# A change to a kernel

A Trainium2 kernel in raw Bass. Each change is traced through the code before it is run; then its result is given, and at the end why.

## The inputs

From the reference program:

~~~python
kernel_name = 'mk_dlrm_tower_d1_rec_r8_5b8383'
~~~

The reference program's inputs, by name, type and shape:

~~~text
r_dense_features: float32 [2048, 128]
ids: int32 [2048, 26]
tbl_0: float32 [125000, 128]
tbl_1: float32 [1000, 128]
tbl_2: float32 [1000, 128]
tbl_3: float32 [12500, 128]
tbl_4: float32 [12500, 128]
tbl_5: float32 [12500, 128]
tbl_6: float32 [12500, 128]
tbl_7: float32 [1250, 128]
tbl_8: float32 [12500, 128]
tbl_9: float32 [12500, 128]
tbl_10: float32 [1000, 128]
tbl_11: float32 [12500, 128]
tbl_12: float32 [1000, 128]
tbl_13: float32 [1250, 128]
tbl_14: float32 [12500, 128]
tbl_15: float32 [1000, 128]
tbl_16: float32 [12500, 128]
tbl_17: float32 [1000, 128]
tbl_18: float32 [1250, 128]
tbl_19: float32 [1250, 128]
tbl_20: float32 [1000, 128]
tbl_21: float32 [1000, 128]
tbl_22: float32 [1000, 128]
tbl_23: float32 [1000, 128]
tbl_24: float32 [1000, 128]
tbl_25: float32 [1000, 128]
W_top1: float32 [607, 512]
b_top1: float32 [512]
W_top2: float32 [512, 256]
b_top2: float32 [256]
W_top3: float32 [256, 1]
~~~

## The kernel

This version passes the check below.

~~~python
from contextlib import ExitStack
import concourse.bass as bass
from concourse import mybir
B = 2048
F = 26
D = 128
P = 128
Q = 4
JJ = P // Q
NT = B // P
TS = 2
NS = NT // TS
SB = TS * P
SJ = TS * JJ
V = F + 1
GC = F
GB = 4
CH = 2 * GB
NC = JJ // CH
CS = TS * NC
HC = CS // 2
N1, N2 = 512, 256
NPAIR = F + F * (F - 1) // 2
LOOKED = (20, 21, 22, 23, 24, 25, 2)
VS = 1000
NK = 8
PK = VS // NK
NO = 4
HK = NK // NO
NX = len(LOOKED)
HS = NO * NX
GATHERED = [[(3, 7)], [(7, 11)], [(11, 15)], [(15, 19)], [(0, 2), (19, 20)]]
NB = len(GATHERED)
BATCH = [[f for run in runs for f in range(*run)] for runs in GATHERED]
SLOT = {f: n for n, f in enumerate(f for b in BATCH for f in b)}
ITEMS = ([("lookup", None, x) for x in range(0, NX, 2)]
         + [("rows", t, k) for t in range(TS) for k in range(NB)])
NP = (NX + 1) // 2
COPIER = ["act"] * NP + ["dve", "act"] * NB
BANK = [m % 3 for m in range(len(ITEMS))]
TILE_READY = [NP + NB, len(ITEMS)]
fp32 = mybir.dt.float32
fp32r = mybir.dt.float32r
int32 = mybir.dt.int32
ALU = mybir.AluOpType
ACT = mybir.ActivationFunctionType
def copied_by(engine, m):
    return COPIER[:m].count(engine)
NZ = 3
ZR = 126
BLOCKS = []
for _chunk, _firsts in enumerate(((0, 12, 24), (3, 15, 18), (6, 9, 21))):
    _row = 0
    for _c in _firsts:
        BLOCKS.append((_c, min(3, GC - _c), _chunk, _row))
        _row += (F - _c) * min(3, GC - _c)
    assert _row <= ZR
def pair_rows():
    start = [D]
    for c in range(GC):
        start.append(start[-1] + F - c)
    rows = [[None] * P for _ in range(NZ)]
    for first, width, chunk, row in BLOCKS:
        for v in range(first + 1, V):
            for c in range(first, first + width):
                if c < v:
                    rows[chunk][row + (v - first - 1) * width + c - first] = start[c] + v - c - 1
    return rows
def build(nc, dense, ids, ids_steps, tables, w1, b1, w2, b2, w3, out):
    ctx = ExitStack()
    with ctx:
        def sb(name, shape, dt=fp32):
            return ctx.enter_context(nc.sbuf_tensor(name, shape, dt))
        def pb(name, shape):
            return ctx.enter_context(nc.psum_tensor(name, shape, fp32))
        def sem(name):
            return ctx.enter_context(nc.semaphore(name))
        ids_all = sb("ids_all", [P, NT, F], int32)
        ids_cur = sb("ids_cur", [P, TS, F], int32)
        ids_row = sb("ids_row", [P, NX, SB], int32)
        block_no = ids_row[:].bitcast(fp32)
        minus_row = sb("minus_row", [P, 1], int32)
        minus_rowf = sb("minus_rowf", [P, 1])
        tab_hi = sb("tab_hi", [P, NX, NK, D], fp32r)
        tab_lo = sb("tab_lo", [P, NX, NK, D], fp32r)
        onehot = sb("onehot", [P, NO, HK, SB], fp32r)
        early = sb("early", [P, (1 + NZ) * N1])
        dense_all = early[:].rearrange("p (n d) -> p n d", n=NT)
        w1raw = early[:].rearrange("p (c n) -> p c n", n=N1)
        dense_t = sb("dense_t", [P, Q, NT * JJ])
        rows = sb("rows", [P, TS, len(SLOT), D])
        vec_t = sb("vec_t", [P, TS, JJ, Q, 32])
        gram = sb("gram", [P, GC, Q, SJ])
        z_hi = sb("z_hi", [P, 1 + NZ, SB], fp32r)
        z_lo = sb("z_lo", [P, 1 + NZ, SB], fp32r)
        z = z_lo[:].bitcast(fp32)
        w1_hi = sb("w1_hi", [P, 1 + NZ, N1], fp32r)
        w1_lo = sb("w1_lo", [P, 1 + NZ, N1], fp32r)
        w2s = sb("w2s", [P, N1 // P, N2])
        w3s = sb("w3s", [P, N2 // P])
        b1s = sb("b1s", [P, N1 // P])
        b2s = sb("b2s", [P, N2 // P])
        h1 = sb("h1", [P, N1 // P, SB])
        h2 = sb("h2", [P, N2 // P, SB])
        w1second = h2[:].rearrange("p c s -> p (c s)")
        y = sb("y", [P, 2, NS])
        y_t = sb("y_t", [2 * NS, P])
        ident = sb("ident", [P, P])
        NSTAGE = GC * SB // (NK * D)
        staged = gram[:].rearrange("p c q j -> p (c q j)")[:, 0:NSTAGE * NK * D].rearrange(
            "p (n e) -> p n e", n=NSTAGE)
        ps_t = [pb(f"ps_t{i}", [P, 4, P]) for i in range(3)]
        ps_g = [pb(f"ps_g{i}", [P, 2, 512]) for i in range(2)]
        ps_h = pb("ps_h", [P, 2, SB])
        s_ids = sem("s_ids")
        s_dense = sem("s_dense")
        s_tab = [sem(f"s_tab{x}") for x in range(NX)]
        s_w = sem("s_w")
        s_zero = sem("s_zero")
        s_ident = sem("s_ident")
        s_rowno = sem("s_rowno")
        s_pad = sem("s_pad")
        s_hi = sem("s_hi")
        s_lo = sem("s_lo")
        s_w1 = sem("s_w1")
        s_w1sum = sem("s_w1sum")
        s_w1hi = sem("s_w1hi")
        s_w1lo = sem("s_w1lo")
        s_go = sem("s_go")
        s_sp = sem("s_sp")
        s_staged = sem("s_staged")
        s_idfirst = sem("s_idfirst")
        s_idrow = sem("s_idrow")
        s_blockfirst = sem("s_blockfirst")
        s_block = sem("s_block")
        s_oh = sem("s_oh")
        s_ohused = sem("s_ohused")
        s_gath = [[sem(f"s_gath{t}_{k}") for k in range(NB)] for t in range(TS)]
        s_dt = sem("s_dt")
        s_dcopy = sem("s_dcopy")
        s_dvec = sem("s_dvec")
        s_rows = sem("s_rows")
        s_copied = {"act": sem("s_vact"), "dve": sem("s_vdve")}
        s_gram = sem("s_gram")
        s_gact = sem("s_gact")
        s_gdve = sem("s_gdve")
        s_z = [sem(f"s_z{c}") for c in range(NZ)]
        s_zpool = [sem(f"s_zpool{c}") for c in range(NZ)]
        s_zhi = sem("s_zhi")
        s_zlo = sem("s_zlo")
        s_h1 = sem("s_h1")
        s_h1act = sem("s_h1act")
        s_h1dve = sem("s_h1dve")
        s_h2 = sem("s_h2")
        s_h2act = sem("s_h2act")
        s_y = sem("s_y")
        s_ycopy = sem("s_ycopy")
        s_yt = sem("s_yt")
        s_yready = sem("s_yready")
        s_out = sem("s_out")
        NI = len(ITEMS)
        ZMOVED = [16 * sum(b[2] == c for b in BLOCKS) for c in range(NZ)]
        WEIGHTS = 4
        def h_out(n):
            return ps_g[n // 2][:, n % 2, 0:SB]
        def dense_out(g):
            return ps_g[g // 2][:, g % 2, :].rearrange("p (n s) -> p n s", n=4)
        def pair_views(b):
            first, width, chunk, row = b
            n = F - first
            return (z[row:row + n * width, 1 + chunk, :],
                    gram[1 + first:V, first:first + width].rearrange("v c q j -> v c (q j)"))
        BY_POOL = BLOCKS[1::3]
        BY_SP = [b for b in BLOCKS if b not in BY_POOL]
        block = ctx.enter_context(nc.Block())
        @block.sync
        def _(sp):
            def load_ids(i):
                sp.dma_start(ids_row[:].rearrange("p x s -> p (x s)"),
                             ids_steps[i, :].partition_broadcast(P)).then_inc(s_idrow, 16)
            for x in range(NX):
                if x >= NSTAGE:
                    sp.wait_ge(s_lo, x - NSTAGE + 1)
                sp.dma_start(staged[0:PK, x % NSTAGE, :],
                             tables[LOOKED[x]].rearrange("(p k) d -> p (k d)", k=NK)).then_inc(s_tab[x], 16)
                if x == 0:
                    for lo, hi in ((0, 1), (1, NX)):
                        sp.dma_start(ids_row[:, lo:hi, :].rearrange("p x s -> p (x s)"),
                                     ids_steps[0, lo * SB:hi * SB].partition_broadcast(P)
                                     ).then_inc(s_idrow if lo else s_idfirst, 16)
                if x == NSTAGE - 1:
                    for q in range(Q):
                        sp.dma_start(dense_all[32 * q:32 * q + 32],
                                     dense.rearrange("(q n j) d -> q j n d", q=Q, j=JJ)[q]).then_inc(s_dense, 16)
            sp.dma_start(w2s[:], w2.rearrange("(c p) n -> p c n", p=P)).then_inc(s_w, 16)
            sp.wait_ge(s_dt, NT // 4)
            sp.dma_start(w1raw, w1[:, 0:1 + NZ, :]).then_inc(s_w1, 16)
            sp.dma_start(w1second, w1[:, 1 + NZ, :]).then_inc(s_w1, 16)
            def move_pairs(i, first=False, last=False):
                if not first:
                    sp.wait_ge(s_h1, i * 2)
                    sp.sem_inc(s_sp, 1)
                sp.wait_ge(s_gact, (i + 1) * HC)
                sp.wait_ge(s_gdve, (i + 1) * HC)
                for b in BY_SP if last else BLOCKS:
                    sp.dma_start(*pair_views(b)).then_inc(s_z[b[2]], 16)
            def step(i, first=False, last=False):
                if not last:
                    sp.wait_ge(s_oh, i * HS + HS)
                    sp.sem_inc(s_sp, 1)
                    load_ids(i + 1)
                move_pairs(i, first, last)
            step(0, first=True)
            with sp.Fori(1, NS - 1) as i:
                step(i)
            step(NS - 1, last=True)
            sp.wait_ge(s_yready, 1)
            for half in range(2):
                sp.dma_start(out.rearrange("(h q i s) o -> h i q (s o)", h=2, q=Q // 2, i=NS)[half],
                             y_t[half * NS:(half + 1) * NS].rearrange("i (q s) -> i q s", q=Q // 2)
                             ).then_inc(s_out, 16)
            sp.wait_ge(s_out, 16 * 2)
        @block.gpsimd
        def _(pool):
            nc.gpsimd.memset(ident[:], 0.0).then_inc(s_zero, 1)
            pool.wait_ge(s_zero, 1)
            nc.gpsimd.affine_select(out=ident[:], in_=ident[:], compare_op=ALU.not_equal, fill=1.0, base=0,
                                    pattern=[[-1, P]], channel_multiplier=1).then_inc(s_ident, 1)
            nc.gpsimd.iota(minus_row[:], pattern=[[0, 1]], base=0, channel_multiplier=-NK).then_inc(s_rowno, 1)
            with pool.Fori(0, NS) as i:
                for t in range(TS):
                    pool.wait_ge(s_staged, i * TS + t + 1)
                    pool.sem_inc(s_go, 1)
                    for k in range(NB):
                        for f in BATCH[k]:
                            pool.indirect_dma_start(
                                out=rows[:, t, SLOT[f], :], out_offset=None, in_=tables[f],
                                in_offset=bass.IndirectOffsetOnAxis(ap=ids_cur[:, t, f:f + 1], axis=0),
                            ).then_inc(s_gath[t][k], 16)
            pool.wait_ge(s_h1, 2 * (NS - 1))
            pool.wait_ge(s_gact, NS * HC)
            pool.wait_ge(s_gdve, NS * HC)
            for b in BY_POOL:
                pool.dma_start(*pair_views(b)).then_inc(s_zpool[b[2]], 16)
        @block.tensor
        def _(pe):
            pe.wait_ge(s_ident, 1)
            def transpose_dense():
                pe.wait_ge(s_dense, 16 * Q)
                for g in range(NT // 4):
                    for n in range(4):
                        last = nc.tensor.transpose(dense_out(g)[:, n, :], dense_all[:, 4 * g + n, :], ident[:])
                    last.then_inc(s_dt, 1)
            def bank_free(i, m, first):
                before = [n for n in range(m) if BANK[n] == BANK[m]]
                if before:
                    e, n = COPIER[before[-1]], before[-1]
                    pe.wait_ge(s_copied[e], i * copied_by(e, NI) + copied_by(e, n + 1))
                elif not first:
                    n = max(n for n in range(NI) if BANK[n] == BANK[m])
                    e = COPIER[n]
                    pe.wait_ge(s_copied[e], i * copied_by(e, NI) - copied_by(e, NI) + copied_by(e, n + 1))
            def transposes(i, t, first):
                for k in range(NB):
                    m = ITEMS.index(("rows", t, k))
                    batch = BATCH[k]
                    pe.wait_ge(s_gath[t][k], (i + 1) * (16 * len(batch)))
                    bank_free(i, m, first)
                    for n, f in enumerate(batch):
                        last = nc.tensor.transpose(ps_t[BANK[m]][:, n, :], rows[:, t, SLOT[f], :], ident[:])
                    last.then_inc(s_rows, 1)
            def lookups(i, first, pairs=range(0, NX, 2)):
                for x in pairs:
                    m = ITEMS.index(("lookup", None, x))
                    bank_free(i, m, first)
                    for n in range(min(2, NX - x)):
                        if first:
                            pe.wait_ge(s_hi, x + n + 1)
                            pe.wait_ge(s_lo, x + n + 1)
                        o = ps_t[BANK[m]][:, 2 * n:2 * n + 2, :]
                        for part in range(NO):
                            h = NO * (x + n) + part
                            pe.wait_ge(s_oh, i * HS + h + 1)
                            for k in range(HK):
                                b = part * HK + k
                                for tab in (tab_hi, tab_lo):
                                    last = nc.tensor.matmul(
                                        o, tab[0:PK, x + n, b, :], onehot[0:PK, part, k, :],
                                        start=(b == 0 and tab is tab_hi),
                                        stop=(b == NK - 1 and tab is tab_lo))
                            last.then_inc(s_ohused, 1)
            def gram_products(i, t, first):
                m = TILE_READY[t]
                for e in ("act", "dve"):
                    pe.wait_ge(s_copied[e], i * copied_by(e, NI) + copied_by(e, m))
                pe.wait_ge(s_dvec, i * TS + t + 1)
                if t == 0 and not first:
                    pe.wait_ge(s_h1act, i * 1)
                if first and t == 0:
                    pe.wait_ge(s_pad, 1)
                for c in range(NC):
                    g = NC * t + c
                    if g == 1 and not first:
                        pe.wait_ge(s_h1dve, i * 1)
                    if g >= 2 or not first:
                        pe.wait_ge(s_gdve if g % 2 else s_gact, i * HC + g // 2)
                    for n in range(CH):
                        jj = CH * c + n
                        last = nc.tensor.matmul(
                            ps_g[g % 2][:, n // GB, (n % GB) * Q * GC:(n % GB + 1) * Q * GC],
                            vec_t[:, t, jj].rearrange("p q v -> p (q v)"), vec_t[:, t, jj, :, 0:GC],
                            start=True, stop=True)
                    last.then_inc(s_gram, 1)
            def layer_one(i, last=False):
                if last:
                    pe.wait_ge(s_gact, NS * HC)
                    pe.wait_ge(s_gdve, NS * HC)
                for c in range(1 + NZ):
                    r = ZR if c else D
                    pe.wait_ge(s_zlo, i * (1 + NZ) + c + 1)
                    for n in range(N1 // P):
                        cols = slice(n * P, (n + 1) * P)
                        for w, x in ((w1_hi, z_hi), (w1_hi, z_lo), (w1_lo, z_hi)):
                            done = nc.tensor.matmul(h_out(n), w[0:r, c, cols], x[0:r, c, :],
                                                    start=(c == 0 and w is w1_hi and x is z_hi),
                                                    stop=(c == NZ and w is w1_lo))
                        if c == NZ and n % 2:
                            done.then_inc(s_h1, 1)
            def layer_two(i, first=False):
                pe.wait_ge(s_h1act, i + 1)
                pe.wait_ge(s_h1dve, i + 1)
                if not first:
                    pe.wait_ge(s_ycopy, i * 1)
                for n in range(N2 // P):
                    for c in range(N1 // P):
                        last = nc.tensor.matmul(ps_h[:, n, :], w2s[:, c, n * P:(n + 1) * P], h1[:, c, :],
                                                start=(c == 0), stop=(c == N1 // P - 1))
                last.then_inc(s_h2, 1)
            def layer_three(i):
                pe.wait_ge(s_h2act, i + 1)
                for half in range(2):
                    for c in range(N2 // P):
                        last = nc.tensor.matmul(ps_h[:, 0, half:half + 1], h2[:, c, half * P:(half + 1) * P],
                                                w3s[:, c:c + 1], start=(c == 0), stop=(c == N2 // P - 1))
                last.then_inc(s_y, 1)
            def step(i, second=False):
                lookups(i, False)
                transposes(i, 0, False)
                layer_one(i - 1)
                transposes(i, 1, False)
                gram_products(i, 0, False)
                layer_two(i - 1, first=second)
                gram_products(i, 1, False)
                layer_three(i - 1)
            lookups(0, True, range(0, 2, 2))
            transpose_dense()
            lookups(0, True, range(2, NX, 2))
            pe.wait_ge(s_dcopy, NT // 4)
            for t in range(TS):
                transposes(0, t, True)
                gram_products(0, t, True)
            pe.wait_ge(s_w, 16 * WEIGHTS)
            pe.wait_ge(s_w1lo, 1)
            step(1, second=True)
            with pe.Fori(2, NS) as i:
                step(i)
            layer_one(NS - 1, last=True)
            layer_two(NS - 1)
            layer_three(NS - 1)
            pe.wait_ge(s_ycopy, NS)
            nc.tensor.transpose(ps_t[0][0:2 * NS, 0, :], y[:].rearrange("p h i -> p (h i)"),
                                ident[:]).then_inc(s_yt, 1)
        def copy_gram(engine_copy, t, c, done):
            g = NC * t + c
            for q in range(Q):
                src = ps_g[g % 2][32 * q:32 * q + 32, :, 0:GB * Q * GC].rearrange(
                    "v b (n c) -> v b n c", n=GB)[:, :, :, GC * q:GC * (q + 1)].rearrange("v b n c -> v c b n")
                at = JJ * t + CH * c
                dst = gram[0:32, :, q, at:at + CH].rearrange("v c (b n) -> v c b n", b=2)
                last = engine_copy(dst, src)
            last.then_inc(done, 1)
        def item_views(m):
            kind, t, k = ITEMS[m]
            bank = ps_t[BANK[m]]
            if kind == "rows":
                at = 0
                for lo, hi in GATHERED[k]:
                    yield (vec_t[:, t, :, :, 1 + lo:1 + hi].rearrange("p j q f -> p f q j"),
                           bank[:, at:at + hi - lo, :].rearrange("p f (q j) -> p f q j", q=Q))
                    at += hi - lo
            else:
                f, n = LOOKED[k], min(2, NX - k)
                yield (vec_t[:].rearrange("p t j q v -> p (t j) q v")[:, :, :, 1 + f:1 + f + n].rearrange(
                           "p j q f -> p f q j"),
                       bank[:, 0:n * TS, :].rearrange("p (f h) s -> p f (h s)", f=n).rearrange(
                           "p f (q j) -> p f q j", q=Q))
        def copy_items(engine, eng, copy, i, kind, t, batches=range(NI)):
            for m in range(NI):
                if ITEMS[m][:2] == (kind, t) and COPIER[m] == engine and ITEMS[m][2] in batches:
                    if kind == "rows":
                        eng.wait_ge(s_rows, i * (TS * NB) + NB * t + ITEMS[m][2] + 1)
                    else:
                        eng.wait_ge(s_ohused, i * HS + NO * min(ITEMS[m][2] + 2, NX))
                    for views in item_views(m):
                        last = copy(*views)
                    last.then_inc(s_copied[engine], 1)
        @block.scalar
        def _(act):
            for q in range(Q):
                act.dma_start(ids_all[32 * q:32 * q + 32],
                              ids.rearrange("(q n j) f -> q j n f", q=Q, j=JJ)[q]).then_inc(s_ids, 16)
            act.dma_start(b1s[:], b1).then_inc(s_w, 16)
            act.dma_start(b2s[:], b2).then_inc(s_w, 16)
            act.dma_start(w3s[:], w3).then_inc(s_w, 16)
            act.wait_ge(s_rowno, 1)
            nc.scalar.copy(minus_rowf[:], minus_row[:]).then_inc(s_rowno, 1)
            act.wait_ge(s_rowno, 2)
            def split_high(x):
                act.wait_ge(s_tab[x], 16)
                nc.scalar.copy(tab_hi[0:PK, x].rearrange("p k d -> p (k d)"),
                               staged[0:PK, x % NSTAGE, :]).then_inc(s_hi, 1)
            def number_first(lo, hi):
                act.wait_ge(s_idrow if lo else s_idfirst, 16)
                nc.scalar.activation(block_no[0:PK, lo:hi], ids_row[0:PK, lo:hi], ACT.Identity,
                                     bias=minus_rowf[0:PK, 0:1]).then_inc(s_block if lo else s_blockfirst, 1)
            split_high(0)
            number_first(0, 1)
            split_high(1)
            number_first(1, NX)
            for x in range(2, NX):
                split_high(x)
                if x == 4:
                    for g in range(NT // 4):
                        act.wait_ge(s_dt, g + 1)
                        nc.scalar.copy(
                            dense_t[:, :, g * 4 * JJ:(g + 1) * 4 * JJ].rearrange("p q (n j) -> p n q j", n=4),
                            dense_out(g).rearrange("p n (q j) -> p n q j", q=Q)).then_inc(s_dcopy, 1)
            def number_blocks(i):
                act.wait_ge(s_idrow, i * 16 + 16)
                nc.scalar.activation(block_no[0:PK], ids_row[0:PK], ACT.Identity,
                                     bias=minus_rowf[0:PK, 0:1]).then_inc(s_block, 1)
            def copy_chunks(i, t):
                for c in range(0, NC, 2):
                    act.wait_ge(s_gram, i * CS + NC * t + c + 1)
                    copy_gram(nc.scalar.copy, t, c, s_gact)
            def relu_one(i):
                act.wait_ge(s_h1, i * 2 + 1)
                for n in range(2):
                    done = nc.scalar.activation(h1[:, n, :], h_out(n), ACT.Relu, bias=b1s[:, n:n + 1])
                done.then_inc(s_h1act, 1)
            def relu_two(i):
                act.wait_ge(s_h2, i + 1)
                for n in range(N2 // P):
                    last = nc.scalar.activation(h2[:, n, :], ps_h[:, n, :], ACT.Relu, bias=b2s[:, n:n + 1])
                last.then_inc(s_h2act, 1)
            def copy_y(i):
                act.wait_ge(s_y, i + 1)
                nc.scalar.copy(y[:, :, bass.ds(i, 1)].rearrange("p h i -> p (h i)"),
                               ps_h[:, 0, 0:2]).then_inc(s_ycopy, 1)
            def split_z(i, last=False):
                act.wait_ge(s_h1, i * 2)
                nc.scalar.copy(z_hi[:, 0, :].rearrange("p (q j) -> p q j", q=Q),
                               dense_t[:, :, bass.ds(i * SJ, SJ)]).then_inc(s_zhi, 1)
                for c in range(NZ):
                    if last:
                        act.wait_ge(s_z[c], (NS - 1) * ZMOVED[c] + 16 * sum(b[2] == c for b in BY_SP))
                        act.wait_ge(s_zpool[c], 16 * sum(b[2] == c for b in BY_POOL))
                    else:
                        act.wait_ge(s_z[c], (i + 1) * ZMOVED[c])
                    nc.scalar.copy(z_hi[0:ZR, 1 + c, :], z[0:ZR, 1 + c, :]).then_inc(s_zhi, 1)
            def step(i, last=False):
                copy_items("act", act, nc.scalar.copy, i, "lookup", None, range(NX - 1))
                split_z(i - 1)
                copy_items("act", act, nc.scalar.copy, i, "lookup", None, range(NX - 1, NX))
                copy_items("act", act, nc.scalar.copy, i, "rows", 0)
                relu_one(i - 1)
                copy_items("act", act, nc.scalar.copy, i, "rows", 1)
                if not last:
                    number_blocks(i + 1)
                copy_chunks(i, 0)
                relu_two(i - 1)
                copy_chunks(i, 1)
                copy_y(i - 1)
            copy_items("act", act, nc.scalar.copy, 0, "lookup", None)
            for t in range(TS):
                copy_items("act", act, nc.scalar.copy, 0, "rows", t)
                copy_chunks(0, t)
                if t == 0:
                    act.wait_ge(s_w1sum, 1)
                    nc.scalar.copy(w1_hi[:], w1raw).then_inc(s_w1hi, 1)
                    number_blocks(1)
            act.wait_ge(s_w, 16 * WEIGHTS)
            step(1)
            with act.Fori(2, NS - 1) as i:
                step(i)
            step(NS - 1, last=True)
            split_z(NS - 1, last=True)
            relu_one(NS - 1)
            relu_two(NS - 1)
            copy_y(NS - 1)
            act.wait_ge(s_yt, 1)
            nc.scalar.copy(y_t[:], ps_t[0][0:2 * NS, 0, :]).then_inc(s_yready, 1)
        @block.vector
        def _(dve):
            nc.vector.memset(vec_t[:, :, :, :, V:], 0.0).then_inc(s_pad, 1)
            nc.vector.memset(z[96:P, 1:, :], 0.0).then_inc(s_pad, 1)
            dve.wait_ge(s_ids, 16 * Q)
            for t in range(TS):
                nc.vector.tensor_copy(ids_cur[:, t, :], ids_all[:, t, :]).then_inc(s_staged, 1)
            def make_onehot(i, parts, first):
                for h in parts:
                    if first and h == 0:
                        dve.wait_ge(s_blockfirst, 1)
                    elif h == (NO if first else 0):
                        dve.wait_ge(s_block, i + 1)
                    if h >= NO or not first:
                        dve.wait_ge(s_ohused, i * HS + h - NO + 1)
                    for k in range(HK):
                        last = nc.vector.tensor_scalar(onehot[0:PK, h % NO, k, :], block_no[0:PK, h // NO, :],
                                                       float((h % NO) * HK + k), None, ALU.is_equal)
                    last.then_inc(s_oh, 1)
            def put_dense(i, t, first):
                if not first:
                    dve.wait_ge(s_gram, i * CS - CS + NC * (t + 1))
                nc.vector.tensor_copy(vec_t[:, t, :, :, 0].rearrange("p j q -> p q j"),
                                      dense_t[:, :, bass.ds(i * SJ + t * JJ, JJ)]).then_inc(s_dvec, 1)
            def stage_ids(i, t):
                dve.wait_ge(s_rows, i * (TS * NB) + NB * (t + 1))
                nc.vector.tensor_copy(ids_cur[:, t, :], ids_all[:, bass.ds(i * TS + TS + t, 1), :]
                                      .rearrange("p o f -> p (o f)")).then_inc(s_staged, 1)
            def copy_chunks(i, t):
                for c in range(1, NC, 2):
                    dve.wait_ge(s_gram, i * CS + NC * t + c + 1)
                    copy_gram(nc.vector.tensor_copy, t, c, s_gdve)
            def relu_one(i):
                dve.wait_ge(s_h1, i * 2 + 2)
                for n in range(2, 4):
                    done = nc.vector.tensor_scalar(h1[:, n, :], h_out(n), b1s[:, n:n + 1], 0.0,
                                                   ALU.add, ALU.max)
                done.then_inc(s_h1dve, 1)
            def split_z(i):
                dve.wait_ge(s_zhi, i * (1 + NZ) + 1)
                nc.vector.tensor_sub(z_lo[:, 0, :].rearrange("p (q j) -> p q j", q=Q),
                                     dense_t[:, :, bass.ds(i * SJ, SJ)],
                                     z_hi[:, 0, :].bitcast(fp32).rearrange("p (q j) -> p q j", q=Q)
                                     ).then_inc(s_zlo, 1)
                for c in range(1, 1 + NZ):
                    dve.wait_ge(s_zhi, i * (1 + NZ) + c + 1)
                    nc.vector.tensor_sub(z_lo[0:ZR, c, :], z[0:ZR, c, :],
                                         z_hi[0:ZR, c, :].bitcast(fp32)).then_inc(s_zlo, 1)
            def step(i, last=False):
                make_onehot(i, range(NO, HS), False)
                split_z(i - 1)
                for t in range(TS):
                    put_dense(i, t, False)
                for t in range(TS):
                    if t == 1:
                        relu_one(i - 1)
                    copy_items("dve", dve, nc.vector.tensor_copy, i, "rows", t)
                    if not last:
                        stage_ids(i, t)
                copy_chunks(i, 0)
                if not last:
                    make_onehot(i + 1, range(NO), False)
                copy_chunks(i, 1)
            def split_low(x):
                dve.wait_ge(s_hi, x + 1)
                nc.vector.tensor_sub(tab_lo[0:PK, x].rearrange("p k d -> p (k d)"),
                                     staged[0:PK, x % NSTAGE, :],
                                     tab_hi[0:PK, x].rearrange("p k d -> p (k d)").bitcast(fp32)).then_inc(s_lo, 1)
            split_low(0)
            make_onehot(0, range(NO), True)
            for x in range(1, NX):
                split_low(x)
                make_onehot(0, range(NO * x, NO * (x + 1)), True)
            dve.wait_ge(s_dcopy, NT // 4)
            for t in range(TS):
                put_dense(0, t, True)
            for t in range(TS):
                copy_items("dve", dve, nc.vector.tensor_copy, 0, "rows", t)
                stage_ids(0, t)
                copy_chunks(0, t)
                if t == 0:
                    dve.wait_ge(s_w1, 16 * 2)
                    nc.vector.tensor_add(w1raw[:, 0, :], w1raw[:, 0, :], w1second).then_inc(s_w1sum, 1)
                    dve.wait_ge(s_w1hi, 1)
                    nc.vector.tensor_sub(w1_lo[:], w1raw, w1_hi[:].bitcast(fp32)).then_inc(s_w1lo, 1)
                    make_onehot(1, range(NO), False)
            dve.wait_ge(s_w, 16 * WEIGHTS)
            with dve.Fori(1, NS - 1) as i:
                step(i)
            step(NS - 1, last=True)
            split_z(NS - 1)
            relu_one(NS - 1)
_TABLES = [f"tbl_{f}" for f in range(F)]
_INS = ["r_dense_features", "ids", *_TABLES, "b_top1", "W_top2", "b_top2", "W_top3"]
_COLUMNS = ["b_top1", "b_top2", "W_top3"]
def kernel(**inputs):
    import numpy as np
    import concourse.bacc as bacc
    from concourse.bass_utils import run_bass_kernel_spmd as run
    nc = bacc.Bacc("TRN2", target_bir_lowering=False, num_devices=1)
    arrays, a = {}, {}
    def give(name, x):
        x = np.ascontiguousarray(x)
        arrays[f"in_{name}"] = x
        a[name] = nc.dram_tensor(f"in_{name}", x.shape, mybir.dt.from_np(x.dtype), kind="ExternalInput").ap()
    for name in _INS:
        x = np.asarray(inputs[name])
        if name in _COLUMNS:
            x = x.reshape(-1, P).T
        give(name, x)
    w = np.asarray(inputs["W_top1"])
    zeros = np.zeros((1, N1), w.dtype)
    chunks = [w[0:D]] + [np.concatenate([zeros if r is None else w[r:r + 1] for r in rows]) for rows in pair_rows()]
    give("W_top1", np.stack(chunks + [w[D + NPAIR:]], axis=1))
    ids = np.asarray(inputs["ids"])[:, list(LOOKED)].reshape(Q, NS, SJ, NX)
    give("ids_steps", ids.transpose(1, 3, 0, 2).reshape(NS, NX * SB))
    out = nc.dram_tensor("out_y", (B, 1), fp32, kind="ExternalOutput").ap()
    build(nc, a["r_dense_features"], a["ids"], a["ids_steps"], [a[t] for t in _TABLES], a["W_top1"],
          a["b_top1"], a["W_top2"], a["b_top2"], a["W_top3"], out)
    r = run(nc, [arrays], core_ids=[0])
    return r.results[0]["out_y"]
~~~

## The check

Each version is built for the chip and then run in the instruction-level simulator with its race detector on. The run must end, and the outputs must be finite and agree with the reference within bounds. A version can fail by a data race, a semaphore race, a deadlock, NaN or inf, wrong values, a read of memory that it has not written, or a refusal by the build. The simulator fills memory that was never written with NaN and refuses most reads of bytes that still belong to an earlier tile.

## Change 1, to the kernel above

~~~diff
--- before.py
+++ after.py
@@ -66,7 +66,7 @@
                 if c < v:
                     rows[chunk][row + (v - first - 1) * width + c - first] = start[c] + v - c - 1
     return rows
-def build(nc, dense, ids, ids_steps, tables, w1, b1, w2, b2, w3, out):
+def build(nc, dense, ids, ids_steps, tables, w1, w2, b2, w3, out):
     ctx = ExitStack()
     with ctx:
         def sb(name, shape, dt=fp32):
@@ -87,6 +87,7 @@
         early = sb("early", [P, (1 + NZ) * N1])
         dense_all = early[:].rearrange("p (n d) -> p n d", n=NT)
         w1raw = early[:].rearrange("p (c n) -> p c n", n=N1)
+        h2 = early[:, 0:N2 // P * SB].rearrange("p (c s) -> p c s", s=SB)
         dense_t = sb("dense_t", [P, Q, NT * JJ])
         rows = sb("rows", [P, TS, len(SLOT), D])
         vec_t = sb("vec_t", [P, TS, JJ, Q, 32])
@@ -96,25 +97,26 @@
         z = z_lo[:].bitcast(fp32)
         w1_hi = sb("w1_hi", [P, 1 + NZ, N1], fp32r)
         w1_lo = sb("w1_lo", [P, 1 + NZ, N1], fp32r)
-        w2s = sb("w2s", [P, N1 // P, N2])
+        w2_hi = sb("w2_hi", [P, N1 // P, N2], fp32r)
+        w2_lo = sb("w2_lo", [P, N1 // P, N2], fp32r)
         w3s = sb("w3s", [P, N2 // P])
-        b1s = sb("b1s", [P, N1 // P])
         b2s = sb("b2s", [P, N2 // P])
-        h1 = sb("h1", [P, N1 // P, SB])
-        h2 = sb("h2", [P, N2 // P, SB])
-        w1second = h2[:].rearrange("p c s -> p (c s)")
+        h1_hi = sb("h1_hi", [P, N1 // P, SB], fp32r)
+        h1_lo = sb("h1_lo", [P, N1 // P, SB], fp32r)
         y = sb("y", [P, 2, NS])
         y_t = sb("y_t", [2 * NS, P])
         ident = sb("ident", [P, P])
-        NSTAGE = GC * SB // (NK * D)
-        staged = gram[:].rearrange("p c q j -> p (c q j)")[:, 0:NSTAGE * NK * D].rearrange(
-            "p (n e) -> p n e", n=NSTAGE)
+        NSTAGE = (GC * SB - N1) // (NK * D)
+        before = gram[:].rearrange("p c q j -> p (c q j)")
+        staged = before[:, 0:NSTAGE * NK * D].rearrange("p (n e) -> p n e", n=NSTAGE)
+        w1second = before[:, NSTAGE * NK * D:NSTAGE * NK * D + N1]
+        assert N1 // P * N2 == NK * D
         ps_t = [pb(f"ps_t{i}", [P, 4, P]) for i in range(3)]
         ps_g = [pb(f"ps_g{i}", [P, 2, 512]) for i in range(2)]
         ps_h = pb("ps_h", [P, 2, SB])
         s_ids = sem("s_ids")
         s_dense = sem("s_dense")
-        s_tab = [sem(f"s_tab{x}") for x in range(NX)]
+        s_tab = [sem(f"s_tab{x}") for x in range(NX + 1)]
         s_w = sem("s_w")
         s_zero = sem("s_zero")
         s_ident = sem("s_ident")
@@ -149,8 +151,8 @@
         s_zhi = sem("s_zhi")
         s_zlo = sem("s_zlo")
         s_h1 = sem("s_h1")
-        s_h1act = sem("s_h1act")
-        s_h1dve = sem("s_h1dve")
+        s_h1hi = sem("s_h1hi")
+        s_h1lo = sem("s_h1lo")
         s_h2 = sem("s_h2")
         s_h2act = sem("s_h2act")
         s_y = sem("s_y")
@@ -159,8 +161,9 @@
         s_yready = sem("s_yready")
         s_out = sem("s_out")
         NI = len(ITEMS)
+        H1C = N1 // P
         ZMOVED = [16 * sum(b[2] == c for b in BLOCKS) for c in range(NZ)]
-        WEIGHTS = 4
+        WEIGHTS = 2
         def h_out(n):
             return ps_g[n // 2][:, n % 2, 0:SB]
         def dense_out(g):
@@ -178,6 +181,7 @@
             def load_ids(i):
                 sp.dma_start(ids_row[:].rearrange("p x s -> p (x s)"),
                              ids_steps[i, :].partition_broadcast(P)).then_inc(s_idrow, 16)
+            sp.dma_start(ids_all[:].rearrange("p n f -> p (n f)"), ids).then_inc(s_ids, 16)
             for x in range(NX):
                 if x >= NSTAGE:
                     sp.wait_ge(s_lo, x - NSTAGE + 1)
@@ -188,17 +192,21 @@
                         sp.dma_start(ids_row[:, lo:hi, :].rearrange("p x s -> p (x s)"),
                                      ids_steps[0, lo * SB:hi * SB].partition_broadcast(P)
                                      ).then_inc(s_idrow if lo else s_idfirst, 16)
-                if x == NSTAGE - 1:
+                if x == 2:
                     for q in range(Q):
                         sp.dma_start(dense_all[32 * q:32 * q + 32],
                                      dense.rearrange("(q n j) d -> q j n d", q=Q, j=JJ)[q]).then_inc(s_dense, 16)
-            sp.dma_start(w2s[:], w2.rearrange("(c p) n -> p c n", p=P)).then_inc(s_w, 16)
+            sp.dma_start(b2s[:], b2).then_inc(s_w, 16)
+            sp.dma_start(w3s[:], w3).then_inc(s_w, 16)
+            sp.wait_ge(s_lo, NX - NSTAGE + 1)
+            sp.dma_start(staged[:, NX % NSTAGE, :].rearrange("p (c n) -> p c n", n=N2),
+                         w2.rearrange("(c p) n -> p c n", p=P)).then_inc(s_tab[NX], 16)
             sp.wait_ge(s_dt, NT // 4)
             sp.dma_start(w1raw, w1[:, 0:1 + NZ, :]).then_inc(s_w1, 16)
             sp.dma_start(w1second, w1[:, 1 + NZ, :]).then_inc(s_w1, 16)
             def move_pairs(i, first=False, last=False):
                 if not first:
-                    sp.wait_ge(s_h1, i * 2)
+                    sp.wait_ge(s_h1, i * H1C)
                     sp.sem_inc(s_sp, 1)
                 sp.wait_ge(s_gact, (i + 1) * HC)
                 sp.wait_ge(s_gdve, (i + 1) * HC)
@@ -237,7 +245,7 @@
                                 out=rows[:, t, SLOT[f], :], out_offset=None, in_=tables[f],
                                 in_offset=bass.IndirectOffsetOnAxis(ap=ids_cur[:, t, f:f + 1], axis=0),
                             ).then_inc(s_gath[t][k], 16)
-            pool.wait_ge(s_h1, 2 * (NS - 1))
+            pool.wait_ge(s_h1, H1C * (NS - 1))
             pool.wait_ge(s_gact, NS * HC)
             pool.wait_ge(s_gdve, NS * HC)
             for b in BY_POOL:
@@ -295,13 +303,13 @@
                     pe.wait_ge(s_copied[e], i * copied_by(e, NI) + copied_by(e, m))
                 pe.wait_ge(s_dvec, i * TS + t + 1)
                 if t == 0 and not first:
-                    pe.wait_ge(s_h1act, i * 1)
+                    pe.wait_ge(s_h1lo, i * H1C - H1C + H1C // 2)
                 if first and t == 0:
                     pe.wait_ge(s_pad, 1)
                 for c in range(NC):
                     g = NC * t + c
                     if g == 1 and not first:
-                        pe.wait_ge(s_h1dve, i * 1)
+                        pe.wait_ge(s_h1lo, i * H1C)
                     if g >= 2 or not first:
                         pe.wait_ge(s_gdve if g % 2 else s_gact, i * HC + g // 2)
                     for n in range(CH):
@@ -316,7 +324,7 @@
                     pe.wait_ge(s_gact, NS * HC)
                     pe.wait_ge(s_gdve, NS * HC)
                 for c in range(1 + NZ):
-                    r = ZR if c else D
+                    r = (D, ZR, ZR, ZR + 1)[c]
                     pe.wait_ge(s_zlo, i * (1 + NZ) + c + 1)
                     for n in range(N1 // P):
                         cols = slice(n * P, (n + 1) * P)
@@ -324,17 +332,20 @@
                             done = nc.tensor.matmul(h_out(n), w[0:r, c, cols], x[0:r, c, :],
                                                     start=(c == 0 and w is w1_hi and x is z_hi),
                                                     stop=(c == NZ and w is w1_lo))
-                        if c == NZ and n % 2:
+                        if c == NZ:
                             done.then_inc(s_h1, 1)
             def layer_two(i, first=False):
-                pe.wait_ge(s_h1act, i + 1)
-                pe.wait_ge(s_h1dve, i + 1)
                 if not first:
                     pe.wait_ge(s_ycopy, i * 1)
                 for n in range(N2 // P):
-                    for c in range(N1 // P):
-                        last = nc.tensor.matmul(ps_h[:, n, :], w2s[:, c, n * P:(n + 1) * P], h1[:, c, :],
-                                                start=(c == 0), stop=(c == N1 // P - 1))
+                    for c in range(H1C):
+                        if n == 0:
+                            pe.wait_ge(s_h1lo, i * H1C + c + 1)
+                        cols = slice(n * P, (n + 1) * P)
+                        for w, x in ((w2_hi, h1_hi), (w2_hi, h1_lo), (w2_lo, h1_hi)):
+                            last = nc.tensor.matmul(ps_h[:, n, :], w[:, c, cols], x[:, c, :],
+                                                    start=(c == 0 and w is w2_hi and x is h1_hi),
+                                                    stop=(c == H1C - 1 and w is w2_lo))
                 last.then_inc(s_h2, 1)
             def layer_three(i):
                 pe.wait_ge(s_h2act, i + 1)
@@ -359,6 +370,7 @@
             for t in range(TS):
                 transposes(0, t, True)
                 gram_products(0, t, True)
+            pe.wait_ge(s_lo, NX + 1)
             pe.wait_ge(s_w, 16 * WEIGHTS)
             pe.wait_ge(s_w1lo, 1)
             step(1, second=True)
@@ -406,12 +418,6 @@
                     last.then_inc(s_copied[engine], 1)
         @block.scalar
         def _(act):
-            for q in range(Q):
-                act.dma_start(ids_all[32 * q:32 * q + 32],
-                              ids.rearrange("(q n j) f -> q j n f", q=Q, j=JJ)[q]).then_inc(s_ids, 16)
-            act.dma_start(b1s[:], b1).then_inc(s_w, 16)
-            act.dma_start(b2s[:], b2).then_inc(s_w, 16)
-            act.dma_start(w3s[:], w3).then_inc(s_w, 16)
             act.wait_ge(s_rowno, 1)
             nc.scalar.copy(minus_rowf[:], minus_row[:]).then_inc(s_rowno, 1)
             act.wait_ge(s_rowno, 2)
@@ -435,6 +441,9 @@
                         nc.scalar.copy(
                             dense_t[:, :, g * 4 * JJ:(g + 1) * 4 * JJ].rearrange("p q (n j) -> p n q j", n=4),
                             dense_out(g).rearrange("p n (q j) -> p n q j", q=Q)).then_inc(s_dcopy, 1)
+            act.wait_ge(s_tab[NX], 16)
+            nc.scalar.copy(w2_hi[:].rearrange("p c n -> p (c n)"),
+                           staged[:, NX % NSTAGE, :]).then_inc(s_hi, 1)
             def number_blocks(i):
                 act.wait_ge(s_idrow, i * 16 + 16)
                 nc.scalar.activation(block_no[0:PK], ids_row[0:PK], ACT.Identity,
@@ -444,10 +453,9 @@
                     act.wait_ge(s_gram, i * CS + NC * t + c + 1)
                     copy_gram(nc.scalar.copy, t, c, s_gact)
             def relu_one(i):
-                act.wait_ge(s_h1, i * 2 + 1)
-                for n in range(2):
-                    done = nc.scalar.activation(h1[:, n, :], h_out(n), ACT.Relu, bias=b1s[:, n:n + 1])
-                done.then_inc(s_h1act, 1)
+                for n in range(H1C):
+                    act.wait_ge(s_h1, i * H1C + n + 1)
+                    nc.scalar.activation(h1_hi[:, n, :], h_out(n), ACT.Relu).then_inc(s_h1hi, 1)
             def relu_two(i):
                 act.wait_ge(s_h2, i + 1)
                 for n in range(N2 // P):
@@ -458,7 +466,7 @@
                 nc.scalar.copy(y[:, :, bass.ds(i, 1)].rearrange("p h i -> p (h i)"),
                                ps_h[:, 0, 0:2]).then_inc(s_ycopy, 1)
             def split_z(i, last=False):
-                act.wait_ge(s_h1, i * 2)
+                act.wait_ge(s_h1, i * H1C)
                 nc.scalar.copy(z_hi[:, 0, :].rearrange("p (q j) -> p q j", q=Q),
                                dense_t[:, :, bass.ds(i * SJ, SJ)]).then_inc(s_zhi, 1)
                 for c in range(NZ):
@@ -484,10 +492,11 @@
             copy_items("act", act, nc.scalar.copy, 0, "lookup", None)
             for t in range(TS):
                 copy_items("act", act, nc.scalar.copy, 0, "rows", t)
-                copy_chunks(0, t)
                 if t == 0:
                     act.wait_ge(s_w1sum, 1)
                     nc.scalar.copy(w1_hi[:], w1raw).then_inc(s_w1hi, 1)
+                copy_chunks(0, t)
+                if t == 0:
                     number_blocks(1)
             act.wait_ge(s_w, 16 * WEIGHTS)
             step(1)
@@ -503,8 +512,9 @@
         @block.vector
         def _(dve):
             nc.vector.memset(vec_t[:, :, :, :, V:], 0.0).then_inc(s_pad, 1)
+            nc.vector.memset(z_hi[96:P, 1:, :].bitcast(fp32), 1.0).then_inc(s_pad, 1)
             nc.vector.memset(z[96:P, 1:, :], 0.0).then_inc(s_pad, 1)
-            dve.wait_ge(s_ids, 16 * Q)
+            dve.wait_ge(s_ids, 16)
             for t in range(TS):
                 nc.vector.tensor_copy(ids_cur[:, t, :], ids_all[:, t, :]).then_inc(s_staged, 1)
             def make_onehot(i, parts, first):
@@ -532,12 +542,12 @@
                 for c in range(1, NC, 2):
                     dve.wait_ge(s_gram, i * CS + NC * t + c + 1)
                     copy_gram(nc.vector.tensor_copy, t, c, s_gdve)
-            def relu_one(i):
-                dve.wait_ge(s_h1, i * 2 + 2)
-                for n in range(2, 4):
-                    done = nc.vector.tensor_scalar(h1[:, n, :], h_out(n), b1s[:, n:n + 1], 0.0,
-                                                   ALU.add, ALU.max)
-                done.then_inc(s_h1dve, 1)
+            def relu_one(i, chunks):
+                for n in chunks:
+                    dve.wait_ge(s_h1hi, i * H1C + n + 1)
+                    nc.vector.scalar_tensor_tensor(out=h1_lo[:, n, :], in0=h_out(n), scalar=0.0,
+                                                   in1=h1_hi[:, n, :].bitcast(fp32), op0=ALU.max,
+                                                   op1=ALU.subtract).then_inc(s_h1lo, 1)
             def split_z(i):
                 dve.wait_ge(s_zhi, i * (1 + NZ) + 1)
                 nc.vector.tensor_sub(z_lo[:, 0, :].rearrange("p (q j) -> p q j", q=Q),
@@ -555,8 +565,10 @@
                     put_dense(i, t, False)
                 for t in range(TS):
                     if t == 1:
-                        relu_one(i - 1)
-                    copy_items("dve", dve, nc.vector.tensor_copy, i, "rows", t)
+                        relu_one(i - 1, range(2))
+                        copy_items("dve", dve, nc.vector.tensor_copy, i, "rows", t, range(1))
+                        relu_one(i - 1, range(2, 4))
+                    copy_items("dve", dve, nc.vector.tensor_copy, i, "rows", t, range(t, NB))
                     if not last:
                         stage_ids(i, t)
                 copy_chunks(i, 0)
@@ -573,28 +585,31 @@
             for x in range(1, NX):
                 split_low(x)
                 make_onehot(0, range(NO * x, NO * (x + 1)), True)
+            dve.wait_ge(s_hi, NX + 1)
+            nc.vector.tensor_sub(w2_lo[:].rearrange("p c n -> p (c n)"), staged[:, NX % NSTAGE, :],
+                                 w2_hi[:].rearrange("p c n -> p (c n)").bitcast(fp32)).then_inc(s_lo, 1)
+            dve.wait_ge(s_w1, 16 * 2)
+            nc.vector.tensor_add(w1raw[:, 0, :], w1raw[:, 0, :], w1second).then_inc(s_w1sum, 1)
             dve.wait_ge(s_dcopy, NT // 4)
             for t in range(TS):
                 put_dense(0, t, True)
             for t in range(TS):
                 copy_items("dve", dve, nc.vector.tensor_copy, 0, "rows", t)
                 stage_ids(0, t)
+                if t == 0:
+                    dve.wait_ge(s_w1hi, 1)
+                    nc.vector.tensor_sub(w1_lo[:], w1raw, w1_hi[:].bitcast(fp32)).then_inc(s_w1lo, 1)
                 copy_chunks(0, t)
                 if t == 0:
-                    dve.wait_ge(s_w1, 16 * 2)
-                    nc.vector.tensor_add(w1raw[:, 0, :], w1raw[:, 0, :], w1second).then_inc(s_w1sum, 1)
-                    dve.wait_ge(s_w1hi, 1)
-                    nc.vector.tensor_sub(w1_lo[:], w1raw, w1_hi[:].bitcast(fp32)).then_inc(s_w1lo, 1)
                     make_onehot(1, range(NO), False)
-            dve.wait_ge(s_w, 16 * WEIGHTS)
             with dve.Fori(1, NS - 1) as i:
                 step(i)
             step(NS - 1, last=True)
             split_z(NS - 1)
-            relu_one(NS - 1)
+            relu_one(NS - 1, range(H1C))
 _TABLES = [f"tbl_{f}" for f in range(F)]
-_INS = ["r_dense_features", "ids", *_TABLES, "b_top1", "W_top2", "b_top2", "W_top3"]
-_COLUMNS = ["b_top1", "b_top2", "W_top3"]
+_INS = ["r_dense_features", *_TABLES, "W_top2", "b_top2", "W_top3"]
+_COLUMNS = ["b_top2", "W_top3"]
 def kernel(**inputs):
     import numpy as np
     import concourse.bacc as bacc
@@ -613,11 +628,14 @@
     w = np.asarray(inputs["W_top1"])
     zeros = np.zeros((1, N1), w.dtype)
     chunks = [w[0:D]] + [np.concatenate([zeros if r is None else w[r:r + 1] for r in rows]) for rows in pair_rows()]
+    chunks[NZ][ZR] = np.asarray(inputs["b_top1"])
     give("W_top1", np.stack(chunks + [w[D + NPAIR:]], axis=1))
-    ids = np.asarray(inputs["ids"])[:, list(LOOKED)].reshape(Q, NS, SJ, NX)
+    ids = np.asarray(inputs["ids"])
+    give("ids", ids.reshape(Q, NT, JJ, F).transpose(0, 2, 1, 3).reshape(P, NT * F))
+    ids = ids[:, list(LOOKED)].reshape(Q, NS, SJ, NX)
     give("ids_steps", ids.transpose(1, 3, 0, 2).reshape(NS, NX * SB))
     out = nc.dram_tensor("out_y", (B, 1), fp32, kind="ExternalOutput").ap()
     build(nc, a["r_dense_features"], a["ids"], a["ids_steps"], [a[t] for t in _TABLES], a["W_top1"],
-          a["b_top1"], a["W_top2"], a["b_top2"], a["W_top3"], out)
+          a["W_top2"], a["b_top2"], a["W_top3"], out)
     r = run(nc, [arrays], core_ids=[0])
     return r.results[0]["out_y"]
~~~

### Trace

1. Hunks in order.
 - `build` drops `b1`; `h2` becomes a view of `early`; `w2s` becomes `w2_hi`/`w2_lo`; `h1` becomes `h1_hi`/`h1_lo`.
 - `w1second` moves to the tail of `gram`; `s_tab` gains an entry; `s_h1act`/`s_h1dve` become `s_h1hi`/`s_h1lo`; `WEIGHTS` is 2.
 - SP: `ids_all` load, `b2s`, `w3s`, W2 into a `staged` slot, dense loads at `x == 2`; SP and Pool count `s_h1` by `H1C`.
 - PE: `s_h1lo` waits, `r` is 127 for chunk 3, `s_h1` per column chunk, three-term `layer_two`.
 - ACT: DMAs removed, W2 split added, `w1_hi` copy before `copy_chunks(0, 0)`, Relu without bias.
 - DVE: ones memset on `z_hi`, `scalar_tensor_tensor`, W2 low part, earlier W1 sum.
 - Host: `b_top1` goes into weight row `ZR`; `ids` is laid out beforehand.

2. SBUF bytes per partition. ids_all 1664, ids_cur 208, ids_row 7168, two minus tensors 8: 9048. Tables 57344: 66392. onehot, early, dense_t at 8192 each: 90968. rows 2·19·128·4 = 19456: 110424. vec_t 32768: 143192. gram 26624: 169816. z pair 8192: 178008. w1 pair 16384: 194392. w2 pair 8192: 202584. h1 pair 8192: 210776. w3s and b2s 16, y 64, y_t 512, ident 512: 211880. The Trainium skill gives about 208 KiB usable. That leaves about 1,000 bytes, more than rounding of the few tiny tensors to 32 bytes would take.

3. Staging. `NSTAGE = (6656 - 512) // 1024` is 6, so `w1second` is elements 6144..6655, clear of every slot. W2 uses slot 7 % 6 = 1, formerly table 1. SP waits `s_lo` >= 7 - 6 + 1 = 2, which is `split_low(1)`; that waited `s_hi` 2, so ACT has also read the slot. The shape is 4·256 = 1024 on 128 partitions. ACT waits `s_tab[NX]`; DVE waits `s_hi` 8. Both reads are covered.

4. Can a gram copy overwrite slot 1 or `w1second` too soon? DVE reads both before its own copies. ACT writes gram only after `act.wait_ge(s_w1sum, 1)`, now ahead of `copy_chunks(0, t)`. That increment sits on the `tensor_add`, queued behind the `w2_lo` subtract; the skill describes VectorE as strict FIFO, and the DRAIN keeps the next op from starting before the pipe empties. The add itself reads `w1second`. The moved ACT block is what makes this hold.

5. Does the startup deadlock? SP at x = 6 needs `s_lo` 1, then `s_lo` 2, then `s_dt` 4. PE reaches `transpose_dense` after the first lookup pair, which needs tables 0 and 1 and onehots 0..7. ACT's `x == 4` block waits on `s_dt`, and its W2 copy only on SP. PE's lookup of x = 6 reuses bank 0 and needs ACT's first lookup copy, which comes after the W2 copy. DVE at h = 27 needs `s_ohused` 24, all within tables 0..5, so it reaches the W2 subtract. Then `s_w1` follows `s_dt`, and `s_dcopy` follows from ACT. No circle here.

6. In the t = 0 block DVE waits `s_w1hi` before its chunks. ACT gives it after its tile-0 row copies, which need PE transposes and the DVE row copies already queued earlier. ACT then copies chunks without needing DVE's `w1_lo`. `make_onehot(1)` waits `s_block` 2 from `number_blocks(1)`, which follows ACT's chunks and the load at `s_oh` 28. It progresses.

7. Bias row. Chunk 2 of `BLOCKS` has 60 + 51 + 15 = 126 rows, so row 126 is free; `chunks[NZ][ZR]` is that chunk's weight row. `z_hi[126, 3]` is 1.0 by memset, since ACT rewrites only `0:ZR`; `z_lo[126, 3]` stays 0.0. The products give w_hi + 0 + w_lo, the bias. PE's `r` of 127 reads only written rows. Both memsets precede `s_w1sum` on DVE, and ACT's first `split_z` is later. The bitcast memset is a plain 4-byte SBUF write starting at partition 96, the same form used for `z`.

8. `s_h1` now gets four increments per step. Step 1 runs `layer_one(0)`: values 1..4; the last `layer_one` reaches 32. SP, Pool and ACT waits of `i * H1C` and 28 mean all earlier `layer_one` matmuls finished. No leftover use of 2 remains among the printed waits.

9. PSUM. Each `h_out(n)` starts its own 2 KiB bank, as `ps_g` is `[P, 2, 512]`. ACT reads bank n, increments `s_h1hi`, and DVE then reads it; PE meanwhile writes another bank. In `gram_products(i, 0)`, g = 0 waits `s_h1lo` >= 4i - 2: at i = 1, chunks 0 and 1, exactly `ps_g[0]`. g = 1 waits 4i, all of `ps_g[1]`. At i = 7 the values are 26 and 28. The DVE increment follows ACT's read, so one wait covers both engines.

10. `scalar_tensor_tensor` has one PSUM tensor and one SBUF tensor; the skill allows at most one PSUM input. max(h, 0) - h1_hi is the residue wanted.

11. Reuse of `h1_hi` and `h1_lo`: `relu_two(i-1)` on ACT waits `s_h2`, and precedes `relu_one(i)`; DVE's write of `h1_lo` then waits `s_h1hi`. `layer_two` waits `s_h1lo` i·4 + c + 1 per chunk during n = 0. `ps_h` is guarded by `s_ycopy` as before, and its two column groups remain sequential.

12. DVE's tile-1 split: m = 9 has `COPIER` "act", so `range(1)` copies nothing on DVE; `range(1, NB)` does k = 1 and 3. Each item is copied once, keeping `copied_by` counts. The intervening `relu_one` needs ACT's Relu, which precedes ACT's tile-1 copies and does not need DVE's. PE reaches `layer_one` before `transposes(i, 1)`, so nothing blocks.

13. `h2` over `early`: the first write is `relu_two(0)` after `s_h2`; PE issued that after `s_w1lo`, so the W1 reads are over. Weights: `s_w` 32 covers `b2s` and `w3s`; `s_lo` 8 covers W2 for PE. DVE no longer reads a bias, so its dropped wait is not missed.

14. Host ids: (Q, NT, JJ, F) transposed to (Q, JJ, NT, F) equals the old partition layout; one DMA gives `s_ids` 16, which DVE awaits in full.

15. No fault was found. The riskiest access is ACT's gram copy over the bytes of W2 and `w1second`, closed by `act.wait_ge(s_w1sum, 1)`. The narrow SBUF margin and the fp32 memset feeding an fp32r matmul are the remaining uncertainty. The forecast is a pass.

Verdict before the run: it passes the check (chance of passing: 85 in 100).

### Result

The version passed the check.

## Why change 1 passed

A near version deadlocked:

~~~text
DeadlockException: Deadlock detected!
simulate(): machine quiescent with 29 timeline(s) still parked — deadlock:
  core 0 I-1574: parked on SemWait { wait: SyncWait { sync_type: semaphore, id: 140, ant_name: Some("s_dt"), wait_mode: sem_ge_imm, wait_value: Some(1), wait_reg: None }, receive_overhead_ns: 8 }
  core 0 I-157: parked on SemWait { wait: SyncWait { sync_type: semaphore, id: 123, ant_name: Some("s_staged"), wait_mode: sem_ge_reg, wait_value: None, wait_reg: Some("Pool_tmp_154") }, receive_overhead_ns: 8 }
[cut]
~~~

From that version to this one:

~~~diff
--- before.py
+++ after.py
@@ -515,5 +515,5 @@
             nc.vector.memset(z_hi[96:P, 1:, :].bitcast(fp32), 1.0).then_inc(s_pad, 1)
             nc.vector.memset(z[96:P, 1:, :], 0.0).then_inc(s_pad, 1)
-            dve.wait_ge(s_ids, 16 * Q)
+            dve.wait_ge(s_ids, 16)
             for t in range(TS):
                 nc.vector.tensor_copy(ids_cur[:, t, :], ids_all[:, t, :]).then_inc(s_staged, 1)
~~~

The change moves the id load from ACT to SP. Four DMAs on `s_ids` become one, `sp.dma_start(ids_all[:].rearrange("p n f -> p (n f)"), ids).then_inc(s_ids, 16)`. In the printed code nothing else increments `s_ids`, so it ends at 16. `dve.wait_ge(s_ids, 16)` meets that value and still waits for the whole load.

The near version kept `dve.wait_ge(s_ids, 16 * Q)`. With `Q = 4` that is 64, which is never reached. DVE stops after its memsets, so no copy increments `s_staged`, and Pool parks there as the message prints. DVE also never runs `split_low(0)` or builds a one-hot. PE stops in its first lookup, before `transpose_dense()`, so `s_dt` stays 0. The entry parked on `s_dt` with value 1 is likely ACT's `act.wait_ge(s_dt, g + 1)` with `g = 0`; SP's own wait there is for 4. DVE's wait itself lies in no printed entry, but the one-line diff fixes it as the root.

The rule comes from the code: a wait value may not exceed the increments that its semaphore receives. The Trainium skill, in its DMA page, says that only the full 16 means that all data of a DMA has landed.

The trace in hindsight. The forecast was right. Step 14 decided the point that the near version breaks: "one DMA gives `s_ids` 16, which DVE awaits in full". It gave this one line and did not list it among the risks in step 15, which named the gram reuse instead. Steps 5 and 6 covered the other startup circles.

One sentence of step 4 goes too far: "The moved ACT block is what makes this hold." On DVE the `tensor_add` already stands ahead of `put_dense(0, t, True)`. PE's first gram product waits for the `s_dvec` of that copy, and ACT's `copy_chunks(0, 0)` waits for `s_gram`, so in the old position too ACT's copy would come behind the add. Its DRAIN clause is also too strong, since the VectorE page lets a next op that is not held start earlier. 

The pass settles the two doubts of step 15: the SBUF total of 211880 bytes was accepted, and the fp32 memset of `z_hi` feeding an fp32r matmul was not refused. Behaviour on a chip is not run.

To carry over. When several DMAs on one semaphore are merged into one, recount the increments that remain, by what each DMA's `then_inc` adds (here 16), and make every wait on that semaphore match the new count, on whichever engine it stands.
